# Group norm, circular 3x3 convolution and orthogonal matching pursuit with residual adds

A Trainium2 kernel in raw Bass, and a series of changes to it. Each change is traced through the code, then its result is given.

The kernel runs images through a software pipeline of periods: period i normalises and convolves image i, runs the five-step pursuit of image i - 1 over two groups of four tiles, and finishes the group 1 reconstruction of image i - 2. Two buffers `xa[0]` and `xa[1]` hold alternate images; the sync engine loads them by quarters and stores them back after the reconstruction has been added. The vector engine searches, picks and solves, with side work from `VECTOR_PLAN` placed between its 40 pursuit slots. The scalar engine writes the scores and runs `SCALAR_PLAN`, the tensor engine convolves, correlates, turns the coefficients `ce` into `ct_ps` and reconstructs, and the GpSimd engine masks `h` and gathers Gram rows. Cross-engine order in the pipeline comes from semaphores whose counts grow by a fixed amount per image; most waits compute theirs with `at`.

## The inputs

The reference program's inputs, by name, type and shape:

~~~text
x: float32 [16, 64, 128, 128]
L0_conv_weight: float32 [64, 64, 3, 3]
L1_conv_dictionary: float32 [1024, 512]
~~~

## The kernel

This version passes the check below.

~~~python
import numpy as np
import concourse.bass as bass
from concourse import mybir
from contextlib import ExitStack
F32 = mybir.dt.float32
F16 = mybir.dt.float16
BF16 = mybir.dt.bfloat16
U32 = mybir.dt.uint32
ALU = mybir.AluOpType
ACT = mybir.ActivationFunctionType
AX = mybir.AxisListType
P = 128
CIN = 64
W = 128
PAIRS = 64
TAPS = 3
PATCH = 4
DIM = CIN * PATCH * PATCH
ND = DIM // P
ATOMS = 512
NA = ATOMS // P
KMAX = 5
T = 4
GROUPS = 2
TILES = T * GROUPS
TP = PAIRS // TILES
CP = 4
CHUNKS = PAIRS // CP
QUARTERS = 4
QP = PAIRS // QUARTERS
XN_RING = 4
SLOTS = GROUPS * KMAX * T
GN_EPS = 1e-5
NORM_EPS = 1e-10
DIAG_EPS = 1e-5
GN_STEPS = 10
PICKS = T * sum(1 + k for k in range(KMAX))
ROWS = T * sum(range(KMAX - 1))
ALG = 1 + 6 * (KMAX - 1) - 1 + 1 + 2 * (KMAX - 1)
VECTOR_PLAN = {
    0: [("ce", 1, 0), ("ce", 1, 1)], 1: [("ce", 1, 2), ("ce", 1, 3), ("xs", 0)], 2: [("xs", 1)], 3: [("ra", 1, 0)],
    4: [("ra", 1, 1), ("ra", 1, 2)], 5: [("ra", 1, 3), ("ra", 1, 4)], 6: [("ra", 1, 5), ("ra", 1, 6)],
    7: [("ra", 1, 7)], 9: [("xs", 2)], 10: [("xs", 3), ("gn", 0, 0)], 11: [("gn", 0, 1)], 12: [("gn", 0, 2)],
    13: [("ca", 0)], 14: [("ca", 1), ("ca", 2)], 15: [("ca", 3), ("ca", 4)], 16: [("ca", 5)],
    17: [("ca", 6), ("ca", 7)], 18: [("ca", 8)], 19: [("ca", 9), ("ca", 10)], 21: [("ca", 11)],
    22: [("ca", 12)], 23: [("ca", 13)], 24: [("ca", 14)],
    25: [("ca", 15), ("ce", 0, 0), ("zs",), ("gn", 1, 0)], 26: [("ce", 0, 1), ("ce", 0, 2)],
    27: [("ce", 0, 3), ("gn", 1, 1)], 28: [("gn", 1, 2)], 29: [("ra", 0, 0)], 30: [("ra", 0, 1), ("ra", 0, 2)],
    31: [("ra", 0, 3)], 32: [("ra", 0, 4), ("ra", 0, 5)], 33: [("ra", 0, 6)], 34: [("ra", 0, 7)],
}
SCALAR_PLAN = {
    1: [("ct", 1, 0), ("ct", 1, 1)], 2: [("ct", 1, 2)], 3: [("ct", 1, 3)],
    4: [("z", 4)], 5: [("z", 5)], 8: [("h", 4), ("z", 6)], 9: [("h", 5), ("z", 7)], 10: [("h", 6)], 11: [("h", 7)],
    12: [("rt", 0)], 13: [("xn", 0), ("xn", 1), ("xn", 2)], 14: [("xn", 3), ("xn", 4)], 15: [("xn", 5), ("xn", 6)],
    16: [("xn", 7)], 17: [("xn", 8), ("xn", 9)], 18: [("xn", 10)], 19: [("xn", 11), ("xn", 12)],
    20: [("xn", 13)], 22: [("xn", 14)], 23: [("xn", 15)],
    26: [("ct", 0, 0)], 27: [("ct", 0, 1), ("ct", 0, 2)], 28: [("ct", 0, 3), ("rt", 1)],
    30: [("z", 0)], 31: [("z", 1)], 35: [("h", 0), ("z", 2)], 36: [("h", 1), ("z", 3)],
    37: [("h", 2)], 38: [("h", 3)],
}
OWN = ("xs", "ca", "zs", "gn", "xn", "rt")
def at(image, per_image, n):
    return image * per_image + n
def preact_conv_pursuit(nc, x, w_taps, atoms, ident_in, avg_in, out):
    images = x.shape[0]
    gram = nc.dram_tensor("gram_rows", (ATOMS, ATOMS), F32).ap()
    ctx = ExitStack()
    with ctx:
        def sb(name, shape, dt=F32):
            return ctx.enter_context(nc.sbuf_tensor(name, shape, dt))
        def sem(name):
            return ctx.enter_context(nc.semaphore(name))
        xa = [sb(f"xa{n}", [P, PAIRS + 2, W]) for n in range(2)]
        xn = sb("xn", [P, XN_RING, CP + 1, W + 2])
        z = sb("z", [P, 2, 2, PATCH, P])
        dn = sb("dn", [P, ND, ATOMS])
        dt_ = sb("dt", [P, NA, ND, P])
        wc = sb("wc", [P, 2 * TAPS, P])
        h = sb("h", [P, TILES, ATOMS])
        u = sb("u", [P, T, KMAX - 1, ATOMS])
        hot = sb("hot", [P, T, ATOMS], BF16)
        mask = sb("mask", [P, T, ATOMS], F16)
        ce = sb("ce", [P, KMAX, ATOMS])
        ct = sb("ct", [P, NA, T * P])
        junk = sb("junk", [P, 4, ATOMS], BF16)
        count = sb("count", [P, ATOMS], F16)
        ident = sb("ident", [P, P])
        avg = sb("avg", [P, P])
        top8 = sb("top8", [P, T, 8])
        idx8 = sb("idx8", [P, T, 8], U32)
        which = sb("which", [P, GROUPS, KMAX, T])
        hsel = sb("hsel", [P, GROUPS, KMAX, T])
        v = sb("v", [P, GROUPS, KMAX, KMAX, T])
        rd = sb("rd", [P, GROUPS, KMAX, T])
        nl = sb("nl", [P, GROUPS, KMAX, KMAX, T])
        na = sb("na", [P, GROUPS, KMAX, T])
        sq = sb("sq", [P, KMAX, T])
        ss = sb("ss", [P, T])
        dd = sb("dd", [P, T])
        xc = sb("xc", [P, GROUPS, KMAX, T])
        tmp = sb("tmp", [P, KMAX, T])
        bn = [sb(f"bn{n}", [P, CHUNKS, 6]) for n in range(2)]
        mv = sb("mv", [P, 2])
        gsc = sb("gsc", [P, 8])
        fac = [sb(f"fac{n}", [P, 2, 2]) for n in range(2)]
        conv_ps = [ctx.enter_context(nc.psum_tensor(f"conv_ps{n}", [P, CP, W], F32)) for n in range(2)]
        gen_ps = [ctx.enter_context(nc.psum_tensor(f"gen_ps{n}", [P, ATOMS], F32)) for n in range(2)]
        ct_ps = ctx.enter_context(nc.psum_tensor("ct_ps", [P, NA, P], F32))
        score = [ctx.enter_context(nc.psum_tensor(f"score{n}", [P, ATOMS], F32)) for n in range(2)]
        st_ps = ctx.enter_context(nc.psum_tensor("st_ps", [P, ATOMS], F32))
        setup(nc, ctx, sem, w_taps, atoms, ident_in, avg_in, gram, dn, dt_, wc, h, u, count, ident, avg,
              rd, gen_ps, ct_ps, st_ps)
        x_loaded = [sem(f"x_loaded{q}") for q in range(QUARTERS)]
        x_edge = [sem(f"x_edge{n}") for n in range(2)]
        vector_passed = sem("vector_passed")
        pool_passed = sem("pool_passed")
        sync_passed = sem("sync_passed")
        out_stored = [sem(f"out_stored{q}") for q in range(QUARTERS)]
        x_stats = sem("x_stats")
        gn_step = sem("gn_step")
        gn_sum = sem("gn_sum")
        gn_root = sem("gn_root")
        xn_ready = sem("xn_ready")
        conv_done = sem("conv_done")
        x1_ready = sem("x1_ready")
        x1_stats = sem("x1_stats")
        z_ready = sem("z_ready")
        corr_done = sem("corr_done")
        h_ready = sem("h_ready")
        h_updated = sem("h_updated")
        h_masked = sem("h_masked")
        score_ready = sem("score_ready")
        top_found = sem("top_found")
        atom_found = sem("atom_found")
        which_ready = sem("which_ready")
        hot_ready = sem("hot_ready")
        mask_ready = sem("mask_ready")
        picked = sem("picked")
        alg_step = sem("alg_step")
        row_step = sem("row_step")
        row_loaded = [sem(f"row_loaded{t}") for t in range(T)]
        ce_ready = sem("ce_ready")
        ce_turned = sem("ce_turned")
        ct_ready = sem("ct_ready")
        recon_done = sem("recon_done")
        recon_added = sem("recon_added")
        LATER = SLOTS - GROUPS * T
        def loaded(eng, q, image, par):
            eng.dma_start(xa[par][:, 1 + q * QP:1 + (q + 1) * QP, :], x[image][:, q * QP:(q + 1) * QP, :])\
                .then_inc(x_loaded[q], 16)
            if q == 0:
                eng.dma_start(xa[par][:, PAIRS + 1, :], x[image][:, 0, :]).then_inc(x_edge[0], 16)
            if q == QUARTERS - 1:
                eng.dma_start(xa[par][:, 0, :], x[image][:, PAIRS - 1, :]).then_inc(x_edge[1], 16)
        def periods(eng, period):
            period(0, 0)
            period(1, 1)
            with eng.Fori(0, (images - 2) // 2) as j:
                period(j * 2 + 2, 0, True)
                period(j * 2 + 3, 1, True)
            period(images, 0)
            period(images + 1, 1)
        def parts(i, loop):
            if loop:
                return True, True, True
            return i < images, 1 <= i <= images, i >= 2
        block = ctx.enter_context(nc.Block())
        @block.sync
        def _(sp):
            for q in range(QUARTERS):
                loaded(sp, q, 0, 0)
            sp.wait_ge(x_edge[0], 16)
            for q in range(QUARTERS // 2):
                sp.wait_ge(x_loaded[q], 16)
                loaded(sp, q, 1, 1)
            def stop_until(sem_, value):
                sp.wait_ge(sem_, value)
                sp.sem_inc(sync_passed, 1)
            def period(i, par, loop=False):
                own, b, p = parts(i, loop)
                if p:
                    stop_until(recon_added, at(i, 2 * ND, -2 * ND))
                    for q in (2, 3):
                        sp.dma_start(out[i - 2][:, q * QP:(q + 1) * QP, :], xa[par][:, 1 + q * QP:1 + (q + 1) * QP, :])\
                            .then_inc(out_stored[q], 16)
                if own:
                    for q in (2, 3):
                        if p:
                            stop_until(out_stored[q], at(i, 16, -16))
                        elif i == 1:
                            stop_until(x_loaded[q], 16)
                            if q == QUARTERS - 1:
                                stop_until(x_edge[1], 16)
                        if not (isinstance(i, int) and i == 0):
                            loaded(sp, q, i, par)
                if b:
                    stop_until(recon_added, at(i, 2 * ND, -ND))
                    for q in (0, 1):
                        sp.dma_start(out[i - 1][:, q * QP:(q + 1) * QP, :],
                                     xa[1 - par][:, 1 + q * QP:1 + (q + 1) * QP, :]).then_inc(out_stored[q], 16)
                    if loop or i + 1 < images:
                        for q in (0, 1):
                            stop_until(out_stored[q], at(i, 16, 0))
                            loaded(sp, q, i + 1, 1 - par)
            period(0, 0)
            period(1, 1)
            with sp.Fori(0, (images - 4) // 2) as j:
                period(j * 2 + 2, 0, True)
                period(j * 2 + 3, 1, True)
            for i in range(images - 2, images + 2):
                period(i, i % 2)
            for q in range(QUARTERS):
                sp.wait_ge(out_stored[q], 16 * images)
        @block.gpsimd
        def _(pool):
            def period(i, par, loop=False):
                _, b, _ = parts(i, loop)
                if not b:
                    return
                img = i - 1
                for g in range(GROUPS):
                    for k in range(KMAX):
                        for t in range(T):
                            if k > 0:
                                n = (g * (KMAX - 1) + k - 1) * T + t
                                pool.wait_ge(h_updated, at(img, LATER, n + 1))
                                pool.tensor_tensor(h[:, g * T + t, :], h[:, g * T + t, :], mask[:, t, :], ALU.mult)\
                                    .then_inc(h_masked, 1)
                        for t in range(T if k < KMAX - 1 else 0):
                            n = (g * KMAX + k) * T + t
                            pool.wait_ge(atom_found, at(img, SLOTS, n + 1))
                            pool.sem_inc(pool_passed, 1)
                            pool.indirect_dma_start(u[:, t, k, :], None, gram,
                                                    bass.IndirectOffsetOnAxis(ap=idx8[:, t, 0:1], axis=0))\
                                .then_inc(row_loaded[t], 16)
            periods(pool, period)
        @block.scalar
        def _(act):
            def extra(what, i, par):
                kind, *a = what
                if kind == "ct":
                    g, t = a
                    img = i - 2 if g else i - 1
                    n = g * T + t
                    act.wait_ge(ce_turned, at(img, TILES * KMAX, (n + 1) * KMAX))
                    if not (isinstance(img, int) and img == 0 and g == 0):
                        act.wait_ge(recon_done, at(img, GROUPS * ND, g * ND))
                    act.activation(ct[:, :, t * P:(t + 1) * P], ct_ps[:], ACT.Copy).then_inc(ct_ready, 1)
                elif kind == "z":
                    t, = a
                    img, q = (i - 1, 1 - par) if t >= T else (i, par)
                    act.wait_ge(gn_step, at(img, 2 * GN_STEPS, 2 * GN_STEPS))
                    if not (isinstance(img, int) and img == 0 and t < 2):
                        act.wait_ge(corr_done, at(img, TILES, t - 1))
                    for ph in range(2):
                        rows = xa[q][:, 1 + t * TP + ph:1 + (t + 1) * TP:2, :]
                        last = act.activation(z[:, t % 2, ph].rearrange("p j (h w) -> p h w j", h=TP // 2),
                                              rows.rearrange("p h (w j) -> p h w j", j=PATCH), ACT.Identity,
                                              scale=fac[q][:, 1, 0:1], bias=fac[q][:, 1, 1:2])
                    last.then_inc(z_ready, 1)
                elif kind == "h":
                    t, = a
                    img = i - 1 if t >= T else i
                    act.wait_ge(corr_done, at(img, TILES, t + 1))
                    if not (isinstance(img, int) and img == 0):
                        act.wait_ge(picked, at(img, GROUPS * PICKS, (t // T + 1) * PICKS - GROUPS * PICKS))
                    act.activation(h[:, t, :], gen_ps[t % 2][:], ACT.Copy).then_inc(h_ready, 1)
                elif kind == "xn":
                    c, = a
                    if c == 0:
                        act.wait_ge(gn_step, at(i, 2 * GN_STEPS, GN_STEPS))
                        for n in range(2):
                            act.wait_ge(x_edge[n], at(i, 16, 16))
                    if not (isinstance(i, int) and i == 0 and c < XN_RING):
                        act.wait_ge(conv_done, at(i, CHUNKS, c - XN_RING + 1))
                    for tau in range(2):
                        src = 1 - tau
                        ps_, pd = slice(64 * src, 64 * src + 64), slice(64 * tau, 64 * tau + 64)
                        rows = slice(c * CP + tau, c * CP + tau + CP + 1)
                        sc, bi = fac[par][ps_, 0, 0:1], fac[par][ps_, 0, 1:2]
                        act.activation(xn[pd, c % XN_RING, :, 1:W + 1], xa[par][ps_, rows, :], ACT.Identity,
                                       scale=sc, bias=bi)
                        for to, of in ((0, W - 1), (W + 1, 0)):
                            last = act.activation(xn[pd, c % XN_RING, :, to:to + 1],
                                                  xa[par][ps_, rows, of:of + 1], ACT.Identity, scale=sc, bias=bi)
                    last.then_inc(xn_ready, 1)
                elif kind == "rt":
                    n, = a
                    act.wait_ge(gn_step, at(i, 2 * GN_STEPS, n * GN_STEPS + 5))
                    act.activation(gsc[:, 4:5], gsc[:, 3:4], ACT.Sqrt).then_inc(gn_root, 1)
            def period(i, par, loop=False):
                own, b, p = parts(i, loop)
                img = i - 1
                for s in range(SLOTS):
                    g, k, t = s // (KMAX * T), s // T % KMAX, s % T
                    if b:
                        if k > 0:
                            act.wait_ge(h_masked, at(img, LATER, (g * (KMAX - 1) + k - 1) * T + t + 1))
                        else:
                            act.wait_ge(h_ready, at(img, TILES, g * T + t + 1))
                        if not (isinstance(img, int) and img == 0 and s < 2):
                            act.wait_ge(atom_found, at(img, SLOTS, s - 1))
                        act.activation(score[s % 2][:], h[:, g * T + t, :], ACT.Abs).then_inc(score_ready, 1)
                    for what in SCALAR_PLAN.get(s, ()):
                        first = what[0] in OWN or (what[0] in "zh" and what[1] < T)
                        second = what[0] in "zh" and what[1] >= T or what[0] == "ct" and what[1] == 0
                        if own if first else b if second else p:
                            extra(what, i, par)
            periods(act, period)
        @block.vector
        def _(dve):
            def stop_until(sem_, value):
                dve.wait_ge(sem_, value)
                dve.sem_inc(vector_passed, 1)
            def extra(what, i, par):
                kind, *a = what
                if kind == "xs":
                    q, = a
                    dve.wait_ge(x_loaded[q], at(i, 16, 16))
                    for c in range(q * CHUNKS // QUARTERS, (q + 1) * CHUNKS // QUARTERS):
                        dve.bn_stats(bn[0][:, c, :], xa[par][:, 1 + c * CP:1 + (c + 1) * CP, :]).then_inc(x_stats, 1)
                elif kind == "ca":
                    c, = a
                    dve.wait_ge(conv_done, at(i, CHUNKS, c + 1))
                    dve.wait_ge(xn_ready, at(i, CHUNKS, min(c + 2, CHUNKS)))
                    dst = xa[par][:, 1 + c * CP:1 + (c + 1) * CP, :]
                    dve.tensor_tensor(dst, conv_ps[c % 2][:], dst, ALU.add).then_inc(x1_ready, 1)
                    if c > 0:
                        x1_stat(i, par, c - 1)
                elif kind == "zs":
                    x1_stat(i, par, CHUNKS - 1)
                elif kind == "gn":
                    gn_part(i, par, *a)
                elif kind == "ce":
                    g, t = a
                    img = i - 2 if g else i - 1
                    n = g * T + t
                    for j in range(KMAX):
                        if t == 0 and j == 0:
                            dve.wait_ge(alg_step, at(img, GROUPS * ALG, (g + 1) * ALG))
                        if not (isinstance(img, int) and img == 0 and n == 0):
                            dve.wait_ge(ce_turned, at(img, TILES * KMAX, (n - 1) * KMAX + j + 1))
                        dve.tensor_scalar(ce[:, j, :], count[:], which[:, g, j, t:t + 1], xc[:, g, j, t:t + 1],
                                          ALU.is_equal, ALU.mult).then_inc(ce_ready, 1)
                elif kind == "ra":
                    g, d = a
                    img, q = (i - 2, par) if g else (i - 1, 1 - par)
                    ph, pj = divmod(d, PATCH)
                    half = PAIRS // GROUPS
                    dst = xa[q][:, 1 + g * half + ph:1 + (g + 1) * half:2, :]\
                        .rearrange("p h (w j) -> p j h w", j=PATCH)[:, pj]
                    dve.wait_ge(recon_done, at(img, GROUPS * ND, g * ND + d + 1))
                    dve.tensor_tensor(dst, gen_ps[d % 2][:].rearrange("p (h w) -> p h w", h=half // 2), dst, ALU.add)\
                        .then_inc(recon_added, 1)
            def x1_stat(i, par, c):
                stop_until(x1_ready, at(i, CHUNKS, c + 1))
                dve.bn_stats(bn[1][:, c, :], xa[par][:, 1 + c * CP:1 + (c + 1) * CP, :]).then_inc(x1_stats, 1)
            def gn_part(i, par, n, part):
                base = n * GN_STEPS
                def after(step):
                    dve.wait_ge(gn_step, at(i, 2 * GN_STEPS, base + step))
                if part == 0:
                    stop_until(x1_stats if n else x_stats, at(i, CHUNKS, CHUNKS))
                    dve.bn_aggr(mv[:], bn[n][:].rearrange("p c s -> p (c s)")).then_inc(gn_step, 1)
                elif part == 1:
                    dve.wait_ge(gn_sum, at(i, 4, 2 * n + 1))
                    dve.tensor_copy(gsc[:, 0:1], st_ps[:, 0:1]).then_inc(gn_step, 1)
                    after(2)
                    dve.tensor_tensor(gsc[:, 1:2], mv[:, 0:1], gsc[:, 0:1], ALU.subtract).then_inc(gn_step, 1)
                    after(3)
                    dve.scalar_tensor_tensor(gsc[:, 2:3], gsc[:, 1:2], gsc[:, 1:2], mv[:, 1:2], ALU.mult, ALU.add)\
                        .then_inc(gn_step, 1)
                    dve.wait_ge(gn_sum, at(i, 4, 2 * n + 2))
                    dve.tensor_scalar(gsc[:, 3:4], st_ps[:, 1:2], GN_EPS, None, ALU.add).then_inc(gn_step, 1)
                else:
                    stop_until(gn_root, at(i, 2, n + 1))
                    dve.reciprocal(gsc[:, 5:6], gsc[:, 4:5]).then_inc(gn_step, 1)
                    after(6)
                    dve.tensor_tensor(gsc[:, 6:7], gsc[:, 3:4], gsc[:, 5:6], ALU.mult).then_inc(gn_step, 1)
                    after(7)
                    dve.tensor_scalar(gsc[:, 7:8], gsc[:, 6:7], gsc[:, 4:5], 0.5, ALU.add, ALU.mult)\
                        .then_inc(gn_step, 1)
                    after(8)
                    dve.reciprocal(fac[par][:, n, 0:1], gsc[:, 7:8]).then_inc(gn_step, 1)
                    after(9)
                    dve.tensor_scalar(fac[par][:, n, 1:2], gsc[:, 0:1], -1.0, fac[par][:, n, 0:1], ALU.mult, ALU.mult)\
                        .then_inc(gn_step, 1)
            def pursuit_step(img, g, k, between):
                base = (g * KMAX + k) * T
                later = (g * (KMAX - 1) + k - 1) * T
                picks = g * PICKS + T * sum(1 + j for j in range(k))
                def search(t):
                    n = base + t
                    stop_until(score_ready, at(img, SLOTS, n + 1))
                    dve.max(top8[:, t, :], score[n % 2][:]).then_inc(top_found, 1)
                def locate(t):
                    n = base + t
                    if k:
                        dve.wait_ge(row_loaded[t], at(img, 16 * GROUPS * (KMAX - 1), 16 * (g * (KMAX - 1) + k)))
                    stop_until(top_found, at(img, SLOTS, n + 1))
                    dve.max_index(idx8[:, t, :], top8[:, t, :], score[n % 2][:]).then_inc(atom_found, 1)
                def to_float(t):
                    dve.wait_ge(atom_found, at(img, SLOTS, base + t + 1))
                    dve.tensor_copy(which[:, g, k, t:t + 1], idx8[:, t, 0:1]).then_inc(which_ready, 1)
                def one_hot(t):
                    dve.wait_ge(which_ready, at(img, SLOTS, base + t + 1))
                    dve.tensor_scalar(hot[:, t, :], count[:], which[:, g, k, t:t + 1], None, ALU.is_equal)\
                        .then_inc(hot_ready, 1)
                    if k == 0:
                        dve.tensor_scalar(mask[:, t, :], count[:], which[:, g, k, t:t + 1], None, ALU.not_equal)\
                            .then_inc(mask_ready, 1)
                def pick(t):
                    n = picks + t * (k + 1)
                    dve.wait_ge(hot_ready, at(img, SLOTS, base + t + 1))
                    for j in range(-1, k):
                        if not (isinstance(img, int) and img == 0 and n < 4):
                            dve.wait_ge(picked, at(img, GROUPS * PICKS, n - 3))
                        dve.tensor_tensor_reduce(
                            out=junk[:, n % 4, :], in0=h[:, g * T + t, :] if j < 0 else u[:, t, j, :],
                            in1=hot[:, t, :], scale=1.0, scalar=0.0, op0=ALU.mult, op1=ALU.add,
                            accum_out=hsel[:, g, k, t:t + 1] if j < 0 else v[:, g, k, j, t:t + 1])\
                            .then_inc(picked, 1)
                        n += 1
                    if 0 < k < KMAX - 1:
                        dve.tensor_tensor(mask[:, t, :], mask[:, t, :], hot[:, t, :], ALU.subtract)\
                            .then_inc(mask_ready, 1)
                for t in range(T):
                    search(t)
                    if t > 0:
                        to_float(t - 1)
                    locate(t)
                    if t > 0:
                        one_hot(t - 1)
                        between(base + t - 1)
                        pick(t - 1)
                to_float(T - 1)
                one_hot(T - 1)
                between(base + T - 1)
                pick(T - 1)
            def algebra(img, g, k):
                n = g * ALG + (1 + 6 * (k - 1) - 1 if k > 1 else k)
                def after(step):
                    dve.wait_ge(alg_step, at(img, GROUPS * ALG, step))
                dve.wait_ge(picked, at(img, GROUPS * PICKS, g * PICKS + T * sum(1 + j for j in range(k + 1))))
                if k == 0:
                    dve.tensor_scalar(na[:, g, 0, :], hsel[:, g, 0, :], -1.0, None, ALU.mult).then_inc(alg_step, 1)
                    return
                after(n)
                dve.scalar_tensor_tensor(nl[:, g, k, 0:k, :], v[:, g, k, 0:k, :], -1.0, rd[:, g, 0:k, :],
                                         ALU.mult, ALU.mult).then_inc(alg_step, 1)
                after(n + 1)
                dst = sq[:, 0:k, :] if k > 1 else ss[:].rearrange("p (a t) -> p a t", a=1)
                dve.tensor_tensor(dst, nl[:, g, k, 0:k, :], v[:, g, k, 0:k, :], ALU.mult).then_inc(alg_step, 1)
                n += 2
                after(n)
                if k > 1:
                    dve.tensor_reduce(ss[:], sq[:, 0:k, :].rearrange("p j t -> p t j"), axis=AX.X, op=ALU.add)\
                        .then_inc(alg_step, 1)
                    n += 1
                    after(n)
                dve.tensor_scalar(dd[:], ss[:], 1.0, DIAG_EPS, ALU.add, ALU.max).then_inc(alg_step, 1)
                after(n + 1)
                dve.reciprocal(rd[:, g, k, :], dd[:]).then_inc(alg_step, 1)
                after(n + 2)
                dve.scalar_tensor_tensor(na[:, g, k, :], hsel[:, g, k, :], -1.0, rd[:, g, k, :], ALU.mult, ALU.mult)\
                    .then_inc(alg_step, 1)
            def coefficients(img, g):
                n = (g + 1) * ALG - 1 - 2 * (KMAX - 1)
                def after(step):
                    dve.wait_ge(alg_step, at(img, GROUPS * ALG, step))
                after(n)
                dve.tensor_scalar(xc[:, g], na[:, g], -1.0, None, ALU.mult).then_inc(alg_step, 1)
                n += 1
                for k in range(KMAX - 1, 0, -1):
                    after(n)
                    dve.tensor_tensor(tmp[:, 0:k, :], nl[:, g, k, 0:k, :],
                                      xc[:, g, k:k + 1, :].to_broadcast([P, k, T]), ALU.mult).then_inc(alg_step, 1)
                    after(n + 1)
                    dve.tensor_tensor(xc[:, g, 0:k, :], xc[:, g, 0:k, :], tmp[:, 0:k, :], ALU.add)\
                        .then_inc(alg_step, 1)
                    n += 2
            def project(img, g, k):
                rows = g * ROWS + T * sum(range(k))
                done = g * ALG + (1 if k == 0 else 6 * k)
                dve.wait_ge(alg_step, at(img, GROUPS * ALG, done))
                for j in range(k):
                    for t in range(T):
                        if j == 0:
                            dve.wait_ge(row_loaded[t], at(img, 16 * GROUPS * (KMAX - 1), 16 * (g * (KMAX - 1) + k + 1)))
                        else:
                            dve.wait_ge(row_step, at(img, GROUPS * ROWS, rows + (j - 1) * T + t + 1))
                        dve.scalar_tensor_tensor(u[:, t, k, :], u[:, t, j, :], nl[:, g, k, j, t:t + 1], u[:, t, k, :],
                                                 ALU.mult, ALU.add).then_inc(row_step, 1)
                for t in range(T):
                    if k == 0:
                        dve.wait_ge(row_loaded[t], at(img, 16 * GROUPS * (KMAX - 1), 16 * (g * (KMAX - 1) + 1)))
                    else:
                        dve.wait_ge(row_step, at(img, GROUPS * ROWS, rows + (k - 1) * T + t + 1))
                    hh = h[:, g * T + t, :]
                    dve.scalar_tensor_tensor(hh, u[:, t, k, :], na[:, g, k, t:t + 1], hh, ALU.mult, ALU.add)\
                        .then_inc(h_updated, 1)
            def period(i, par, loop=False):
                own, b, p = parts(i, loop)
                def between(s):
                    for what in VECTOR_PLAN.get(s, ()):
                        if own if what[0] in OWN else b if what[1] == 0 else p:
                            extra(what, i, par)
                for g in range(GROUPS):
                    for k in range(KMAX):
                        if not b:
                            for t in range(T):
                                between((g * KMAX + k) * T + t)
                            continue
                        pursuit_step(i - 1, g, k, between)
                        algebra(i - 1, g, k)
                        if k < KMAX - 1:
                            project(i - 1, g, k)
                    if b:
                        coefficients(i - 1, g)
            periods(dve, period)
        @block.tensor
        def _(pe):
            def turn(img, g):
                for t in range(T):
                    n = g * T + t
                    for j in range(KMAX):
                        pe.wait_ge(ce_ready, at(img, TILES * KMAX, n * KMAX + j + 1))
                        if j == 0 and not (isinstance(img, int) and img == 0 and n == 0):
                            pe.wait_ge(ct_ready, at(img, TILES, n))
                        for a in range(NA):
                            last = pe.matmul(ct_ps[:, a, :], ce[:, j, a * P:(a + 1) * P], ident[:], is_transpose=True,
                                             start=(j == 0 and a == 0), stop=(j == KMAX - 1), skip_group_check=True)
                        last.then_inc(ce_turned, 1)
            def recon(img, g):
                for d in range(ND):
                    if d == 0:
                        pe.wait_ge(ct_ready, at(img, TILES, (g + 1) * T))
                    if d < 2:
                        after = img + 1 if g else img
                        pe.wait_ge(h_ready, at(after, TILES, (T if g else TILES) - 1 + d)
                                   if not (isinstance(after, int) and after >= images) else at(images - 1, TILES, TILES))
                    else:
                        pe.wait_ge(recon_added, at(img, GROUPS * ND, g * ND + d - 1))
                    for a in range(NA):
                        last = pe.matmul(gen_ps[d % 2][:], dt_[:, a, d, :], ct[:, a, :], start=(a == 0), stop=(a == NA - 1))
                    last.then_inc(recon_done, 1)
            def correlate(img, half):
                for t in range(half * T, half * T + T):
                    pe.wait_ge(z_ready, at(img, TILES, t + 1))
                    if t % T >= 2:
                        pe.wait_ge(h_ready, at(img, TILES, t - 1))
                    elif not (isinstance(img, int) and img == 0):
                        pe.wait_ge(recon_added, at(img, GROUPS * ND, (1 + half) * ND - GROUPS * ND - 1 + t % T))
                    elif half:
                        pe.wait_ge(h_ready, t - 1)
                    for d in range(ND):
                        last = pe.matmul(gen_ps[t % 2][:], z[:, t % 2, d // PATCH, d % PATCH, :], dn[:, d, :],
                                         start=(d == 0), stop=(d == ND - 1))
                    last.then_inc(corr_done, 1)
            def average(i, n):
                pe.wait_ge(gn_step, at(i, 2 * GN_STEPS, n * GN_STEPS + 1))
                pe.matmul(st_ps[:, 0:1], avg[:], mv[:, 0:1], start=True, stop=True).then_inc(gn_sum, 1)
                pe.wait_ge(gn_step, at(i, 2 * GN_STEPS, n * GN_STEPS + 4))
                pe.matmul(st_ps[:, 1:2], avg[:], gsc[:, 2:3], start=True, stop=True).then_inc(gn_sum, 1)
            def convolve(i):
                for c in range(CHUNKS):
                    pe.wait_ge(xn_ready, at(i, CHUNKS, c + 1))
                    if not (isinstance(i, int) and i == 0 and c < 2):
                        pe.wait_ge(x1_ready, at(i, CHUNKS, c - 1))
                    for m in range(2 * TAPS):
                        rows, tap = divmod(m, TAPS)
                        last = pe.matmul(conv_ps[c % 2][:], wc[:, m, :], xn[:, c % XN_RING, rows:rows + CP, tap:tap + W],
                                         start=(m == 0), stop=(m == 2 * TAPS - 1))
                    last.then_inc(conv_done, 1)
            def period(i, par, loop=False):
                own, b, p = parts(i, loop)
                if p:
                    turn(i - 2, 1)
                    recon(i - 2, 1)
                if b:
                    correlate(i - 1, 1)
                if own:
                    average(i, 0)
                    convolve(i)
                if b:
                    turn(i - 1, 0)
                if own:
                    average(i, 1)
                if b:
                    recon(i - 1, 0)
                if own:
                    correlate(i, 0)
            periods(pe, period)
def setup(nc, ctx, sem, w_taps, atoms, ident_in, avg_in, gram, dn, dt_, wc, h, u, count, ident, avg,
          rd, gen_ps, ct_ps, st_ps):
    atoms_in = sem("atoms_in")
    consts_in = sem("consts_in")
    taps_in = sem("taps_in")
    cleared = sem("cleared")
    squared = sem("squared")
    summed = sem("summed")
    rooted = sem("rooted")
    inverse = sem("inverse")
    scaled = sem("scaled")
    gram_done = sem("gram_done")
    gram_copied = sem("gram_copied")
    gram_out = sem("gram_out")
    turned = sem("turned")
    turned_copied = sem("turned_copied")
    counted = sem("counted")
    ones = h[:, 7, 0:P]
    with nc.Block() as block:
        @block.sync
        def _(sp):
            sp.dma_start(dn[:], atoms).then_inc(atoms_in, 16)
            sp.dma_start(ident[:], ident_in).then_inc(consts_in, 16)
            sp.dma_start(avg[:], avg_in).then_inc(consts_in, 16)
            sp.wait_ge(cleared, 1)
            for row in range(2):
                for tau in range(2):
                    for s in range(2):
                        a = 2 * row + tau - s
                        if 0 <= a < TAPS:
                            sp.dma_start(wc[64 * tau:64 * tau + 64, row * TAPS:(row + 1) * TAPS, 64 * s:64 * s + 64],
                                         w_taps[:, a, :, :]).then_inc(taps_in, 16)
            sp.wait_ge(taps_in, 16 * 6)
            for a in range(NA):
                sp.wait_ge(gram_copied, 2 * a + 2)
                sp.dma_start(gram[a * P:(a + 1) * P, :], u[:, a, 0, :]).then_inc(gram_out, 16)
            sp.wait_ge(gram_out, 16 * NA)
        @block.gpsimd
        def _(pool):
            pool.iota(count[:], [[1, ATOMS]], base=0, channel_multiplier=0,
                      allow_small_or_imprecise_dtypes=True).then_inc(counted, 1)
            pool.wait_ge(counted, 1)
        @block.scalar
        def _(act):
            act.wait_ge(atoms_in, 16)
            for d in range(ND):
                act.activation(u[:, d // 2, d % 2, :], dn[:, d, :], ACT.Square).then_inc(squared, 1)
            act.wait_ge(summed, 1)
            act.activation(h[:, 0, :], st_ps[:], ACT.Sqrt).then_inc(rooted, 1)
            for n in range(2 * NA):
                act.wait_ge(turned, n + 1)
                a, half = divmod(n, 2)
                act.activation(dt_[:, a, half * 4:half * 4 + 4, :], ct_ps[:], ACT.Copy).then_inc(turned_copied, 1)
        @block.vector
        def _(dve):
            dve.memset(wc[:], 0.0).then_inc(cleared, 1)
            dve.memset(ones, 1.0).then_inc(cleared, 1)
            dve.memset(rd[:], 1.0)
            dve.wait_ge(rooted, 1)
            dve.tensor_scalar(h[:, 1, :], h[:, 0, :], 1e-20, None, ALU.max).then_inc(inverse, 1)
            dve.wait_ge(inverse, 1)
            dve.reciprocal(h[:, 2, :], h[:, 1, :]).then_inc(inverse, 1)
            dve.wait_ge(inverse, 2)
            dve.tensor_tensor(h[:, 3, :], st_ps[:], h[:, 2, :], ALU.mult).then_inc(inverse, 1)
            dve.wait_ge(inverse, 3)
            dve.tensor_tensor(h[:, 4, :], h[:, 3, :], h[:, 1, :], ALU.add).then_inc(inverse, 1)
            dve.wait_ge(inverse, 4)
            dve.tensor_scalar(h[:, 5, :], h[:, 4, :], 0.5, NORM_EPS, ALU.mult, ALU.add).then_inc(inverse, 1)
            dve.wait_ge(inverse, 5)
            dve.reciprocal(h[:, 6, :], h[:, 5, :]).then_inc(inverse, 1)
            dve.wait_ge(inverse, 6)
            for d in range(ND):
                dve.tensor_tensor(dn[:, d, :], dn[:, d, :], h[:, 6, :], ALU.mult).then_inc(scaled, 1)
            dve.wait_ge(consts_in, 32)
            for a in range(NA):
                dve.wait_ge(gram_done, a + 1)
                dve.tensor_copy(u[:, a, 0, :], gen_ps[a % 2][:]).then_inc(gram_copied, 1)
                dve.wait_ge(gram_copied, 2 * a + 1)
                diag = u[:, a, 0, a * P:(a + 1) * P]
                dve.scalar_tensor_tensor(diag, ident[:], DIAG_EPS, diag, ALU.mult, ALU.add).then_inc(gram_copied, 1)
        @block.tensor
        def _(pe):
            pe.wait_ge(cleared, 2)
            for d in range(ND):
                pe.wait_ge(squared, d + 1)
                last = pe.matmul(st_ps[:], ones, u[:, d // 2, d % 2, :], start=(d == 0), stop=(d == ND - 1))
            last.then_inc(summed, 1)
            pe.wait_ge(scaled, ND)
            for a in range(NA):
                if a >= 2:
                    pe.wait_ge(gram_copied, 2 * a - 3)
                for d in range(ND):
                    last = pe.matmul(gen_ps[a % 2][:], dn[:, d, a * P:(a + 1) * P], dn[:, d, :],
                                     start=(d == 0), stop=(d == ND - 1))
                last.then_inc(gram_done, 1)
            pe.wait_ge(consts_in, 32)
            for n in range(2 * NA):
                a, half = divmod(n, 2)
                if n >= 1:
                    pe.wait_ge(turned_copied, n)
                for m in range(4):
                    last = pe.transpose(ct_ps[:, m, :], dn[:, half * 4 + m, a * P:(a + 1) * P], ident[:])
                last.then_inc(turned, 1)
def kernel(x, L0_conv_weight, L1_conv_dictionary):
    import concourse.bacc as bacc
    from concourse.bass_utils import run_bass_kernel_spmd
    x, weight, dictionary = (np.asarray(a) for a in (x, L0_conv_weight, L1_conv_dictionary))
    images = x.shape[0]
    arrays = {
        "x_pairs": np.ascontiguousarray(x.reshape(images, CIN, PAIRS, 2, W).transpose(0, 3, 1, 2, 4))
                     .reshape(images, P, PAIRS, W),
        "w_taps": np.ascontiguousarray(weight.transpose(1, 2, 3, 0)),
        "atoms": np.ascontiguousarray(dictionary.reshape(CIN, 2, 2, PATCH, ATOMS).transpose(2, 0, 1, 3, 4))
                   .reshape(P, ND, ATOMS),
        "ident_in": np.eye(P, dtype=np.float32),
        "avg_in": np.kron(np.ones((2, 2)), np.kron(np.eye(CIN // 2), np.full((2, 2), 0.25))).astype(np.float32),
    }
    nc = bacc.Bacc("TRN2", target_bir_lowering=False, num_devices=1)
    ins = [nc.dram_tensor(n, a.shape, mybir.dt.from_np(a.dtype), kind="ExternalInput").ap() for n, a in arrays.items()]
    y = nc.dram_tensor("y_pairs", (images, P, PAIRS, W), F32, kind="ExternalOutput").ap()
    preact_conv_pursuit(nc, *ins, y)
    r = run_bass_kernel_spmd(nc, [arrays], core_ids=[0])
    got = r.results[0]["y_pairs"]
    return np.ascontiguousarray(got.reshape(images, 2, CIN, PAIRS, W).transpose(0, 2, 3, 1, 4)).reshape(x.shape)
~~~

## The check

Each version is built for the chip and then run in the instruction-level simulator with its race detector on. The run must end, and the outputs must be finite and agree with the reference within bounds. A version can fail by a data race (a PSUM bank conflict among them), a semaphore race, a deadlock, NaN or inf, wrong values, a read of memory that it has not written, or a refusal by the build. The simulator fills memory that was never written with NaN and refuses most reads of bytes that still belong to an earlier tile.

## Change 1, to the kernel above

~~~diff
--- before.py
+++ after.py
@@ -186,11 +186,11 @@
                 if own:
                     for q in (2, 3):
                         if p:
-                            stop_until(out_stored[q], at(i, 16, -16))
+                            sp.wait_ge(out_stored[q], at(i, 16, -16))
                         elif i == 1:
-                            stop_until(x_loaded[q], 16)
+                            sp.wait_ge(x_loaded[q], 16)
                             if q == QUARTERS - 1:
-                                stop_until(x_edge[1], 16)
+                                sp.wait_ge(x_edge[1], 16)
                         if not (isinstance(i, int) and i == 0):
                             loaded(sp, q, i, par)
                 if b:
~~~

In the sync engine's period, the waits before the loads of quarters 2 and 3 become plain wait_ge calls, without the sync_passed increment of stop_until. Two things are to be checked: whether every DMA that loaded issues there stays behind its out_stored[q] wait, and whether image 0's increments of x_loaded[q] and x_edge[1] are complete before image 1's can begin.

For q = 2 `loaded` issues one DMA, into rows 33 to 48 of `xa[par]`; for q = 3 it issues two, into rows 49 to 64 and into `xa[par][:, 0, :]`. `sp.wait_ge(out_stored[q], at(i, 16, -16))` stands ahead of them. The Trainium skill (DMA: Bandwidth & Descriptors) says that a semaphore wait happens on the issuing sequencer before dispatch, so it holds SP itself, and the edge row's DMA as well as the quarter's. One store per image adds 16, so 16(i - 1) needs the stores of images 0 to i - 2, the last of them read from `xa[par]`. In `stop_until` the dropped increment came after this same wait, and nothing waits on `sync_passed`.

Image 0's loads add 16 to each of `x_loaded[2]`, `x_loaded[3]` and `x_edge[1]`. For i = 1 `p` is false, so `elif i == 1:` runs: `sp.wait_ge(x_loaded[q], 16)` for both quarters, and `sp.wait_ge(x_edge[1], 16)` for q = 3, before `loaded(sp, q, i, par)`. Up to there only image 0's DMA has been issued on each semaphore, so 16 takes all of its increments. Image 1's begin afterwards.

Verdict: it passes the check.

Result: the version passed the check.

## Change 2, to the kernel above

~~~diff
--- before.py
+++ after.py
@@ -38,21 +38,21 @@
 ROWS = T * sum(range(KMAX - 1))
 ALG = 1 + 6 * (KMAX - 1) - 1 + 1 + 2 * (KMAX - 1)
 VECTOR_PLAN = {
-    0: [("ce", 1, 0), ("ce", 1, 1)], 1: [("ce", 1, 2), ("ce", 1, 3), ("xs", 0)], 2: [("xs", 1)], 3: [("ra", 1, 0)],
-    4: [("ra", 1, 1), ("ra", 1, 2)], 5: [("ra", 1, 3), ("ra", 1, 4)], 6: [("ra", 1, 5), ("ra", 1, 6)],
-    7: [("ra", 1, 7)], 9: [("xs", 2)], 10: [("xs", 3), ("gn", 0, 0)], 11: [("gn", 0, 1)], 12: [("gn", 0, 2)],
-    13: [("ca", 0)], 14: [("ca", 1), ("ca", 2)], 15: [("ca", 3), ("ca", 4)], 16: [("ca", 5)],
-    17: [("ca", 6), ("ca", 7)], 18: [("ca", 8)], 19: [("ca", 9), ("ca", 10)], 21: [("ca", 11)],
+    1: [("ra", 1, 0), ("xs", 0)], 2: [("xs", 1), ("ra", 1, 1)], 3: [("ra", 1, 2), ("ra", 1, 3)],
+    4: [("ra", 1, 4), ("ra", 1, 5)], 5: [("ra", 1, 6)], 6: [("ra", 1, 7)],
+    9: [("xs", 2)], 10: [("xs", 3), ("gn", 0, 0)], 11: [("gn", 0, 1), ("gn", 0, 2)],
+    13: [("ca", 0), ("ca", 1)], 14: [("ca", 2), ("ca", 3)], 15: [("ca", 4)], 16: [("ca", 5), ("ca", 6)],
+    17: [("ca", 7), ("ca", 8)], 18: [("ca", 9)], 19: [("ca", 10)], 21: [("ca", 11)],
     22: [("ca", 12)], 23: [("ca", 13)], 24: [("ca", 14)],
     25: [("ca", 15), ("ce", 0, 0), ("zs",), ("gn", 1, 0)], 26: [("ce", 0, 1), ("ce", 0, 2)],
     27: [("ce", 0, 3), ("gn", 1, 1)], 28: [("gn", 1, 2)], 29: [("ra", 0, 0)], 30: [("ra", 0, 1), ("ra", 0, 2)],
     31: [("ra", 0, 3)], 32: [("ra", 0, 4), ("ra", 0, 5)], 33: [("ra", 0, 6)], 34: [("ra", 0, 7)],
 }
 SCALAR_PLAN = {
-    1: [("ct", 1, 0), ("ct", 1, 1)], 2: [("ct", 1, 2)], 3: [("ct", 1, 3)],
-    4: [("z", 4)], 5: [("z", 5)], 8: [("h", 4), ("z", 6)], 9: [("h", 5), ("z", 7)], 10: [("h", 6)], 11: [("h", 7)],
-    12: [("rt", 0)], 13: [("xn", 0), ("xn", 1), ("xn", 2)], 14: [("xn", 3), ("xn", 4)], 15: [("xn", 5), ("xn", 6)],
-    16: [("xn", 7)], 17: [("xn", 8), ("xn", 9)], 18: [("xn", 10)], 19: [("xn", 11), ("xn", 12)],
+    0: [("ct", 1, 2)], 1: [("ct", 1, 3)],
+    3: [("z", 4)], 4: [("z", 5)], 7: [("h", 4), ("z", 6)], 8: [("h", 5), ("z", 7)], 9: [("h", 6)], 10: [("h", 7)],
+    11: [("rt", 0)], 12: [("xn", 0), ("xn", 1), ("xn", 2)], 13: [("xn", 3), ("xn", 4)], 14: [("xn", 5), ("xn", 6)],
+    15: [("xn", 7)], 16: [("xn", 8), ("xn", 9)], 17: [("xn", 10)], 18: [("xn", 11), ("xn", 12)],
     20: [("xn", 13)], 22: [("xn", 14)], 23: [("xn", 15)],
     26: [("ct", 0, 0)], 27: [("ct", 0, 1), ("ct", 0, 2)], 28: [("ct", 0, 3), ("rt", 1)],
     30: [("z", 0)], 31: [("z", 1)], 35: [("h", 0), ("z", 2)], 36: [("h", 1), ("z", 3)],
@@ -240,7 +240,7 @@
                 kind, *a = what
                 if kind == "ct":
                     g, t = a
-                    img = i - 2 if g else i - 1
+                    img = i - 2 if g and t >= 2 else i - 1
                     n = g * T + t
                     act.wait_ge(ce_turned, at(img, TILES * KMAX, (n + 1) * KMAX))
                     if not (isinstance(img, int) and img == 0 and g == 0):
@@ -306,6 +306,9 @@
                         second = what[0] in "zh" and what[1] >= T or what[0] == "ct" and what[1] == 0
                         if own if first else b if second else p:
                             extra(what, i, par)
+                if b:
+                    for t in (0, 1):
+                        extra(("ct", 1, t), i, par)
             periods(act, period)
         @block.vector
         def _(dve):
@@ -333,10 +336,11 @@
                     gn_part(i, par, *a)
                 elif kind == "ce":
                     g, t = a
-                    img = i - 2 if g else i - 1
+                    img = i - 1
                     n = g * T + t
                     for j in range(KMAX):
                         if t == 0 and j == 0:
+                            dve.wait_ge(which_ready, at(img, GROUPS * KMAX, (g + 1) * KMAX))
                             dve.wait_ge(alg_step, at(img, GROUPS * ALG, (g + 1) * ALG))
                         if not (isinstance(img, int) and img == 0 and n == 0):
                             dve.wait_ge(ce_turned, at(img, TILES * KMAX, (n - 1) * KMAX + j + 1))
@@ -399,15 +403,12 @@
                         dve.wait_ge(row_loaded[t], at(img, 16 * GROUPS * (KMAX - 1), 16 * (g * (KMAX - 1) + k)))
                     stop_until(top_found, at(img, SLOTS, n + 1))
                     dve.max_index(idx8[:, t, :], top8[:, t, :], score[n % 2][:]).then_inc(atom_found, 1)
-                def to_float(t):
+                def one_hot(t):
                     dve.wait_ge(atom_found, at(img, SLOTS, base + t + 1))
-                    dve.tensor_copy(which[:, g, k, t:t + 1], idx8[:, t, 0:1]).then_inc(which_ready, 1)
-                def one_hot(t):
-                    dve.wait_ge(which_ready, at(img, SLOTS, base + t + 1))
-                    dve.tensor_scalar(hot[:, t, :], count[:], which[:, g, k, t:t + 1], None, ALU.is_equal)\
+                    dve.tensor_scalar(hot[:, t, :], count[:], idx8[:, t, 0:1], None, ALU.is_equal)\
                         .then_inc(hot_ready, 1)
                     if k == 0:
-                        dve.tensor_scalar(mask[:, t, :], count[:], which[:, g, k, t:t + 1], None, ALU.not_equal)\
+                        dve.tensor_scalar(mask[:, t, :], count[:], idx8[:, t, 0:1], None, ALU.not_equal)\
                             .then_inc(mask_ready, 1)
                 def pick(t):
                     n = picks + t * (k + 1)
@@ -427,14 +428,13 @@
                 for t in range(T):
                     search(t)
                     if t > 0:
-                        to_float(t - 1)
+                        one_hot(t - 1)
                     locate(t)
                     if t > 0:
-                        one_hot(t - 1)
                         between(base + t - 1)
                         pick(t - 1)
-                to_float(T - 1)
                 one_hot(T - 1)
+                dve.tensor_copy(which[:, g, k, :], idx8[:, :, 0]).then_inc(which_ready, 1)
                 between(base + T - 1)
                 pick(T - 1)
             def algebra(img, g, k):
@@ -517,6 +517,9 @@
                             project(i - 1, g, k)
                     if b:
                         coefficients(i - 1, g)
+                if b:
+                    for t in range(T):
+                        extra(("ce", 1, t), i, par)
             periods(dve, period)
         @block.tensor
         def _(pe):
~~~

Group 1's ce work and its first two ct copies move to the end of the preceding period, both plans are reslotted, and one_hot compares against idx8, with one which copy per step. Two things are to be checked: whether the ce_ready, ce_turned and ct_ready waits form no cycle across the period boundary, and whether idx8 keeps each pick until hot, mask and which have read it.

At the end of vector period i, `extra(("ce", 1, t), i, par)` fills tiles 4 to 7 of image i - 1, tile n waiting for the turn of tile n - 1. PE turns these tiles at the start of period i + 1, after `recon(i - 1, 0)` and `correlate(i, 0)`, which need only slots up to 38 of period i. Tile n also needs `ct_ready` n. Count 4 comes from slots 26 to 28. Counts 5 and 6 come from the copies ending scalar period i, which need `ce_turned` 25 and 30, tiles 4 and 5. Count 7 comes from slot 0, needing 35; its score uses `h` from slot 35. Every wait in this chain names an earlier tile or an earlier stage of the same tile, so no cycle closes.

The next step's `max_index` overwrites `idx8`. `one_hot(T - 1)` waits for all four finds, and the `which` copy follows it. `hot`, `mask` and that copy stand ahead of `pick(T - 1)` on the vector queue, a strict FIFO by the Trainium skill (PSUM — Partial Sum Buffer), and `algebra` waits for every `picked`. The gather's read is covered by `row_loaded[t]` in `locate`.

Verdict: it passes the check.

Result: the version passed the check.

## Change 3, on top of change 2

~~~diff
--- before.py
+++ after.py
@@ -578,7 +578,6 @@
             def period(i, par, loop=False):
                 own, b, p = parts(i, loop)
                 if p:
-                    turn(i - 2, 1)
                     recon(i - 2, 1)
                 if b:
                     correlate(i - 1, 1)
@@ -593,6 +592,8 @@
                     recon(i - 1, 0)
                 if own:
                     correlate(i, 0)
+                if b:
+                    turn(i - 1, 1)
             periods(pe, period)
 def setup(nc, ctx, sem, w_taps, atoms, ident_in, avg_in, gram, dn, dt_, wc, h, u, count, ident, avg,
           rd, gen_ps, ct_ps, st_ps):
~~~

On the tensor engine, group 1's turn moves from the start of a period to the end of the period before, called with i - 1 under b. Two things are to be checked: whether turn still runs exactly once per image, ahead of the recon that reads its ct, and whether the ce_ready and ct_ready counts it waits for are reached without work the tensor engine issues later.

`turn(i - 1, 1)` runs under `b`, which holds for i = 1 to `images`, so it runs once for each of images 0 to `images` - 1. It is the last call of PE's period. The next PE call is `recon(i - 2, 1)` at the top of the following period, which there names the same image, under `p` for periods 2 to `images` + 1. Turn is followed directly by recon, as in the version it starts from, and recon waits for `ct_ready` 8 of that image.

For tiles 4 to 7 the turn needs `ce_ready` 21 to 40 and `ct_ready` 4 to 7 of image i - 1. The `ce` work ending vector period i supplies the former; of PE, tile n there waits only for the turn of tile n - 1. `ct_ready` 4 comes from slots 26 to 28, 5 and 6 from the copies ending scalar period i after `ce_turned` 25 and 30, and 7 from the next slot 0 after 35. The `z`, `h` and `ra` items up to slot 38 need PE work no later than `recon(i - 1, 0)` and `correlate(i, 0)`, all of it issued before this turn. No count rests on later PE work.

Verdict: it passes the check.

Result: the version passed the check.

## Change 4, to the kernel above

~~~diff
--- before.py
+++ after.py
@@ -179,7 +179,7 @@
             def period(i, par, loop=False):
                 own, b, p = parts(i, loop)
                 if p:
-                    stop_until(recon_added, at(i, 2 * ND, -2 * ND))
+                    sp.wait_ge(recon_added, at(i, 2 * ND, -2 * ND))
                     for q in (2, 3):
                         sp.dma_start(out[i - 2][:, q * QP:(q + 1) * QP, :], xa[par][:, 1 + q * QP:1 + (q + 1) * QP, :])\
                             .then_inc(out_stored[q], 16)
~~~

The sync engine's wait on recon_added before the stores of quarters 2 and 3 becomes a plain wait_ge, without the sync_passed increment. Two things are to be checked: whether the second store, which has no wait of its own, also starts only after recon_added reaches its count, and whether that count covers every ra addition to the rows of xa[par] that both stores read.

`sp.wait_ge(recon_added, at(i, 2 * ND, -2 * ND))` stands before `for q in (2, 3):`, and both `sp.dma_start` calls to `out[i - 2]` come after it in SP's stream. A wait of this kind is made by the issuing sequencer before it dispatches a DMA; the DMA engines themselves wait on no semaphore. SP therefore issues neither store until the wait has passed, and the second needs no wait of its own. In `stop_until` the dropped increment only followed this wait, and nothing waits on `sync_passed`.

`ND` is 8, so the count is 16(i - 1). Each image adds 16: eight `("ra", 0, d)` in slots 29 to 34 of one vector period, then eight `("ra", 1, d)` in slots 3 to 7 of the next. In that order the last increment counted is `("ra", 1, 7)` of image i - 2. The stores read rows 33 to 64 of `xa[par]`. With g = 1, `dst` starts at row 33 + `ph` with step 2, and `divmod(d, PATCH)` gives both values of `ph` and all four of `pj`. All eight additions are counted, so both stores read finished rows.

Verdict: it passes the check.

Result: the version passed the check.

## Change 5, to the kernel above

~~~diff
--- before.py
+++ after.py
@@ -240,7 +240,7 @@
                 kind, *a = what
                 if kind == "ct":
                     g, t = a
-                    img = i - 2 if g else i - 1
+                    img = i - 2 if g and t >= 2 else i - 1
                     n = g * T + t
                     act.wait_ge(ce_turned, at(img, TILES * KMAX, (n + 1) * KMAX))
                     if not (isinstance(img, int) and img == 0 and g == 0):
~~~

In the scalar engine's extra, the ct copies of group 1 for t of 0 and 1 now compute their counts from image i - 1 instead of i - 2. Two things are to be checked: whether ce_turned can reach the count awaited in slot 1 without later scalar work, and whether the recon_done count awaited there matches the recon that last read ct.

In period 2 `p` holds, and slot 1 of `SCALAR_PLAN` runs `("ct", 1, 0)`. With t = 0 the new line gives `img` = 1, so `act.wait_ge(ce_turned, at(img, TILES * KMAX, (n + 1) * KMAX))` asks for 40 + 25 = 65. PE adds five per tile. `turn(0, 0)` in period 1 brings 20. `turn(0, 1)` opens period 2: tile 4 needs `ct_ready` 4, which slots 26 to 28 of scalar period 1 gave, and brings `ce_turned` to 25. Tile 5 then waits for `ct_ready` 5. The fifth increment belongs to the very copy that is waiting in slot 1 for 65, while the missing 40 turns all lie behind PE's wait. The two engines hold each other.

The `recon_done` wait there becomes 16 + 8 = 24. The recon that last read `ct` is `recon(0, 0)`, which makes the count 8. A count of 24 lies beyond `recon(0, 1)`, which itself needs `ct_ready` 8 from these copies. That is a second circle, but its line follows the `ce_turned` wait, so the first one stops the kernel.

Verdict: it deadlocks.

Result: the version deadlocked.

~~~text
DeadlockException: Deadlock detected!
simulate(): machine quiescent with 13 timeline(s) still parked — deadlock:
  Core 0: PE waits for ACT, ACT waits for PE.
  The program has branches, so an instruction said to be still to come may never run.
  Core 0: PE is stuck at I-10714 (Matmult, kernel.py:531): ct_ready (Sem156) is 4 and must be >= 5. ACT I-2137 (Activation, kernel.py:248) would add 1, but comes 1 instruction after I-12568, where ACT is stuck; 27 more instructions would add to it.
  Core 0: ACT is stuck at I-12568 (FusedRegOps, just before kernel.py:248): ce_turned (Sem155) is 25 and must be >= 65. PE I-10679 (Matmult, kernel.py:531) adds 1 on each pass of its loop, and PE is stuck in that loop at I-10714; 139 more instructions would add to it.
[cut]
~~~
